# A change to a kernel

A Trainium2 kernel in raw Bass. Each change is traced through the code before it is run; then its result is given, and at the end why.

## The inputs

The reference program's inputs, by name, type and shape:

~~~text
x: float32 [8, 112, 256]
ctx_768: float32 [8, 375, 192]
L0_attn_W_in: float32 [256, 1160]
L0_attn_W_out: float32 [512, 256]
L0_attn_dt_bias: float32 [8]
L0_attn_A_log: float32 [8]
L0_attn_D_skip: float32 [8]
L0_attn_norm_weight: float32 [512]
L0_xattn_Wq: float32 [256, 1024]
L0_xattn_Wk: float32 [192, 1024]
L0_xattn_Wv: float32 [192, 1024]
L0_xattn_Wo: float32 [1024, 256]
L0_xattn_bo: float32 [256]
L0_ffn_Wg: float32 [256, 8]
L0_ffn_W1: float32 [8, 256, 512]
L0_ffn_W2: float32 [8, 512, 256]
L1_attn_wq: float32 [256, 64]
L1_attn_bq: float32 [64]
L1_attn_wqc: float32 [64, 128]
L1_attn_bqc: float32 [128]
L1_attn_wqr: float32 [256, 128]
L1_attn_bqr: float32 [128]
L1_attn_wkv: float32 [256, 64]
L1_attn_bkv: float32 [64]
L1_attn_wkr: float32 [256, 128]
L1_attn_bkr: float32 [128]
L1_attn_wkc: float32 [64, 128]
L1_attn_bkc: float32 [128]
L1_attn_wv: float32 [64, 256]
L1_attn_bv: float32 [256]
L1_attn_wo: float32 [256, 256]
L1_attn_bo: float32 [256]
L1_xattn_Wq: float32 [256, 1024]
L1_xattn_Wk: float32 [192, 1024]
L1_xattn_Wv: float32 [192, 1024]
L1_xattn_Wo: float32 [1024, 256]
L1_xattn_bo: float32 [256]
L1_ffn_base_w: float32 [256, 256]
L1_ffn_base_b: float32 [256]
L1_ffn_lora_A: float32 [256, 8]
L1_ffn_lora_B: float32 [8, 8, 256]
L1_ffn_router_w: float32 [8, 256]
L1_ffn_router_b: float32 [8]
~~~

## The kernel

This version passes the check below. Parts that the changes do not touch are left out, as marked.

~~~python
from contextlib import ExitStack
import numpy as np
import concourse.bass as bass
from concourse import mybir
F32 = mybir.dt.float32
F32R = mybir.dt.float32r
BF16 = mybir.dt.bfloat16
ALU = mybir.AluOpType
ACT = mybir.ActivationFunctionType
AX_X = mybir.AxisListType.X
EXP_LN = "natural_log_exp_and_others"
B, T, D = 8, 112, 256
N = B * T
S, DC = 375, 192
KD = D // 128
ST, SP_ = 3, S // 3
SE = S + 1
CB = DC - 128
EPS = 1e-5
# ... lines 20 to 24 left out
INNER = 1024
# ... lines 26 to 30 left out
C_ID = 0
# ... lines 32 to 56 left out
    inv = 1.0 / np.float32(10000.0) ** (np.arange(PAIRS, dtype=np.float32) / np.float32(PAIRS))
# ... lines 58 to 63 left out
def accumulate(pe, out, pairs):
    last = None
    for k, (lhs, rhs) in enumerate(pairs):
        last = pe.matmul(out, lhs, rhs, start=(k == 0), stop=(k == len(pairs) - 1))
    return last
# ... lines 69 to 73 left out
def wait_past(eng, sem, value):
    if not isinstance(value, int) or value > 0:
        eng.wait_ge(sem, value)
class Chain:
    def __init__(self, eng, sem, links):
        self.eng, self.sem, self.links, self.item, self.done = eng, sem, links, 0, links
    def start(self, item):
        assert self.done == self.links, f"{self.sem.name}: {self.done} links"
        self.item, self.done = item, 0
    def resume(self, item, done):
        self.item, self.done = item, done
    def link(self, ins):
        self.done += 1
        ins.then_inc(self.sem, 1)
        self.eng.wait_ge(self.sem, self.item * self.links + self.done)
# ... lines 89 to 108 left out
class Core:
    def __init__(self, nc, ctx):
        self.nc = nc
        self.phase_sems = []
        sb = lambda name, shape: ctx.enter_context(nc.sbuf_tensor(name, shape, F32))
        self.x = sb("x", [T, B, D])
        self.xt = sb("xt", [128, KD, N])
        self.const = sb("const", [128, C_END])
        self.rows = sb("rows", [T, R_END])
        self.bank = [ctx.enter_context(nc.psum_tensor(f"bank{k}", [128, 512], F32)) for k in range(8)]
        self.loaded = ctx.enter_context(nc.semaphore("const_loaded"))
        self.wq, self.wk, self.wv = sb("wq", [128, KD, INNER]), sb("wk", [128, 2, INNER]), sb("wv", [128, 2, INNER])
        self.wo, self.bo = sb("wo", [128, INNER // 128, D]), sb("bo", [T, D])
        self.xw_loaded = ctx.enter_context(nc.semaphore("cross_weights_loaded"))
# ... lines 123 to 128 left out
    def sem(self, name):
        self.phase_sems.append(self.nc.alloc_semaphore(name=name))
        return self.phase_sems[-1]
# ... lines 132 to 156 left out
    def load_lora_weights(self, sp, d):
        w = self.lora_w
        for at, end, n in ((0, D, "base_wt"), (D, D + E1, "router_wt"), (D + E1, W_LORA, "lora_a")):
            sp.dma_start(w[:, :, at:end], d[n].rearrange("(c p) n -> p c n", p=128)).then_inc(self.lora_loaded, 16)
        sp.dma_start(self.lora_bias[:, :], d["ffn_bias"]).then_inc(self.lora_loaded, 16)
        sp.dma_start(self.lora_b[:, :], d["lora_b"]).then_inc(self.lora_loaded, 16)
    def c(self, rows, start, width):
        return self.const[0:rows, start:start + width]
def project_time_and_gate(core, d, zs, dt, dta, cosine, sine):
    nc = core.nc
    bank = core.bank
    with ExitStack() as ctx:
        sb = lambda name, shape: ctx.enter_context(nc.sbuf_tensor(name, shape, F32))
# ... lines 170 to 181 left out
        angles_ready, act_chain, dve_chain = core.sem("angles_ready"), core.sem("p1_act"), core.sem("p1_dve")
# ... lines 183 to 265 left out
    bank = core.bank
    with ExitStack() as ctx:
        sb = lambda name, shape: ctx.enter_context(nc.sbuf_tensor(name, shape, F32))
        pair = lambda name, shape: [sb(f"{name}{p}", shape) for p in range(2)]
# ... lines 270 to 282 left out
        res, normed = sb("res", [T, D]), sb("normed", [T, D])
        stats, mv, rstd, pad = sb("stats", [T, 6]), sb("mv", [T, 2]), sb("rstd", [T, 1]), sb("pad", [T, 1])
        sem = lambda name: core.sem("ss_" + name)
# ... lines 286 to 289 left out
        turned, turned_copied = sem("turned"), sem("turned_copied")
        scores_ready, mix_ready, y_ready, y2_ready = sem("scores_ready"), sem("mix_ready"), sem("y_ready"), sem("y2_ready")
        yt_ready, yt_copied, rms_ready, out_ready = sem("yt_ready"), sem("yt_copied"), sem("rms_ready"), sem("out_ready")
        var_ready, rstd_ready, normed_ready, nt_ready, nt_copied = (
            sem("var_ready"), sem("rstd_ready"), sem("normed_ready"), sem("nt_ready"), sem("nt_copied"))
        front_chain, middle_chain, end_chain, act_chain = sem("dve_front"), sem("dve_middle"), sem("dve_end"), sem("act")
        with nc.Block() as block:
            @block.sync
            def _(sp):
                def load(i, p):
                    wait_past(sp, xs_ready, i - 1)
                    sp.dma_start(xt_in[p][:, :, :], d["xt_items"][i].rearrange("(c p) n -> p c n", p=128)).then_inc(x_loaded[p], 16)
                core.load_cross_weights(sp, d, 0)
                with sp.Fori(1, B // 2) as k:
                    load(2 * k, 0)
                    load(2 * k + 1, 1)
# ... lines 306 to 333 left out
                def scores(i):
                    pe.wait_ge(turned_copied, 2 * i + 2)
                    wait_past(pe, yt_copied, i)
                    for h in range(H0):
                        half = slice(h % 2 * NS, (h % 2 + 1) * NS)
                        last = pe.matmul(bank[7 * (1 - h % 2)][0:T, h // 2 * T:(h // 2 + 1) * T], rot_t[half, 0, h // 2, :],
                                         rot_t[half, 1, h // 2, :], start=True, stop=True)
                    last.then_inc(scores_ready, 1)
                def weigh(i, p):
                    pe.wait_ge(mix_ready, i + 1)
                    pe.wait_ge(xdt_ready, i + 1)
                    for h in range(H0):
                        last = pe.matmul(bank[5][0:T, h * P0:(h + 1) * P0], mix[:, h, :], xs_dt[p][:, h * P0:(h + 1) * P0],
                                         start=True, stop=True)
                    last.then_inc(y_ready, 1)
# ... lines 349 to 412 left out
                def copy_turned(i):
                    dve.wait_ge(turned, i + 1)
                    wait_past(dve, scores_ready, i)
                    dve.tensor_copy(rot_t[:, 1, :, :], bank[6][:, 0:4 * T].rearrange("n (m t) -> n m t", m=4)).then_inc(turned_copied, 1)
# ... lines 417 to 441 left out
                def normalize(i):
                    dve.wait_ge(rstd_ready, i + 1)
                    chain_e.link(dve.tensor_scalar(normed[:, :], res[:, :], mv[:, 0:1], rstd[:, :], ALU.subtract, ALU.mult))
                    dve.sem_inc(normed_ready, 1)
                    chain_e.link(dve.tensor_copy(core.x[:, i, :], normed[:, :]))
# ... lines 447 to 468 left out
                def copy_turned(i):
                    act.wait_ge(turned, i + 1)
                    wait_past(act, scores_ready, i)
                    act.copy(rot_t[:, 0, :, :], bank[5][:, 0:4 * T].rearrange("n (m t) -> n m t", m=4)).then_inc(turned_copied, 1)
# ... lines 473 to 502 left out
                def deviation(i):
                    act.wait_ge(var_ready, i + 1)
                    chain.link(act.activation(rstd[:, :], mv[:, 1:2], ACT.Ln))
                    chain.link(act.activation(rstd[:, :], rstd[:, :], ACT.Exp, scale=-0.5))
                    act.sem_inc(rstd_ready, 1)
# ... lines 508 to 539 left out
def cross_attention(core, d, layer):
    nc = core.nc
    G, DH = ((16, 64), (8, 128))[layer]
    PER = 128 // DH
    U = G // PER
    SCALE = DH ** -0.5
    M = INNER // 128
    HU = U // 2
    bank = core.bank
    RA, RB, OUT, NT = "ra", "rb", "out", "nt"
# ... lines 550 to 574 left out
        return next(n for b, n, kind, a in jobs(u, heads, front, tail) if kind == what)
# ... lines 576 to 580 left out
    with ExitStack() as ctx:
        sb = lambda name, shape: ctx.enter_context(nc.sbuf_tensor(f"x{layer}_{name}", shape, F32))
        sbr = lambda name, shape: ctx.enter_context(nc.sbuf_tensor(f"x{layer}_{name}", shape, F32R))
        pair = lambda name, shape: [sb(f"{name}{p}", shape) for p in range(2)]
        pair_r = lambda name, shape: [sbr(f"{name}{p}", shape) for p in range(2)]
        ctx_t = pair("ctx_t", [128, 2, SE])
        rest_high = sbr("rest_high", [128, SE])
        ctx_high, ctx_low, ctx_rest = pair_r("ctx_high", [128, SE]), pair_r("ctx_low", [128, SE]), pair_r("ctx_rest", [128, SE])
        w_high, w_low, w_rest, w_rest_low = (
            {n: sbr(f"w{n}_{part}", [128, INNER]) for n in "kv"} for part in ("high", "low", "rest", "rest_low"))
        kt, v, qt = pair("kt", [128, M, S]), pair("v", [SP_, ST, INNER]), pair("qt", [128, M, T])
        prob = pair("prob", [T, S])
        prob_t = [[sb(f"prob_t{p}{e}", [SP_, ST, T]) for e in range(PER)] for p in range(2)]
        negmax, total, inv = sb("negmax", [T, G]), sb("total", [T, G]), sb("inv", [T, INNER])
        inv_head = sb("inv_head", [T, G])
        r_sb, ot = pair("r_sb", [128, HU, T]), sb("ot", [128, M, T])
        res, normed = sb("res", [T, D]), sb("normed", [T, D])
        stats, mv, rstd, pad = sb("stats", [T, 6]), sb("mv", [T, 2]), sb("rstd", [T, 1]), sb("pad", [T, 1])
        sem = lambda name: core.sem(f"x{layer}_{name}")
        ctx_loaded = [sem("ctx_loaded0"), sem("ctx_loaded1")]
        job_ready, job_used = [sem("job_ready0"), sem("job_ready1")], [sem("job_used0"), sem("job_used1")]
        s_ready, max_ready, p_ready, pt_ready, pt_copied, pv_done = (
            sem("s_ready"), sem("max_ready"), sem("p_ready"), sem("pt_ready"), sem("pt_copied"), sem("pv_done"))
        inv_head_ready, inv_ready, ot_ready = sem("inv_head_ready"), sem("inv_ready"), sem("ot_ready")
        var_ready, rstd_ready, normed_ready = sem("var_ready"), sem("rstd_ready"), sem("normed_ready")
        dve_chain, act_chain = sem("dve"), sem("act")
        split_chain, split_done, w_rounded, w_split = sem("split_chain"), sem("split_done"), sem("w_rounded"), sem("w_split")
        bias_added = sem("bias_added")
        S_BANK = lambda u, e: bank[2 + (e if PER == 2 else u % 2)]
        T_BANK = lambda u, e: bank[4 + (e if PER == 2 else u % 2)]
# ... lines 611 to 623 left out
        with nc.Block() as block:
            @block.sync
            def _(sp):
                for i in range(B):
                    if i >= 2:
                        sp.wait_ge(split_done, i - 1)
                    sp.dma_start(ctx_t[i % 2][:, :, :], d["ctx_t"][i].rearrange("(c p) n -> p c n", p=128)).then_inc(ctx_loaded[i % 2], 16)
                if layer == 1:
                    core.load_lora_weights(sp, d)
# ... lines 633 to 670 left out
            def _(pe):
# ... lines 672 to 692 left out
                def weigh(i, u, p):
# ... lines 694 to 697 left out
                    at = u % HU * T
# ... lines 699 to 704 left out
                def job(i, p, b, n, kind, a):
                    q = 1 - p
                    heads, out = parts(i)[0], bank[b]
# ... lines 708 to 738 left out
                def round_(i, p):
                    heads, front, tail = parts(i)
# ... lines 741 to 757 left out
            def empty(eng, i, p, b, n, kind, a, copy):
                q, src = 1 - p, bank[b]
# ... lines 760 to 771 left out
            def _(dve):
                chain = Chain(dve, dve_chain, 5)
                def copy(out, in_, scale):
                    if scale is None:
                        return dve.tensor_copy(out, in_)
                    return dve.tensor_scalar(out, in_, scale, None, ALU.mult)
                def row_max(i, u):
                    for e in range(PER):
                        g = u * PER + e
                        if e == 0:
                            dve.wait_ge(s_ready, i * U + u + 1)
                        dve.tensor_reduce(negmax[:, g:g + 1], S_BANK(u, e)[0:T, 0:S], AX_X, ALU.max, negate=True).then_inc(max_ready, 1)
                def copy_turned(i, u):
                    for e in range(PER):
                        dve.wait_ge(pt_ready, (i * U + u) * PER + e + 1)
                        dve.tensor_copy(prob_t[u % 2][e][:, :, :], T_BANK(u, e)[0:SP_, 0:ST * T]
                                        .rearrange("s (k t) -> s k t", k=ST)).then_inc(pt_copied, 1)
# ... lines 789 to 792 left out
                def divide(i, half, n):
                    dve.wait_ge(pv_done, i * U + (half + 1) * HU)
                    dve.wait_ge(job_used[0], n)
                    dve.tensor_tensor(ot[:, half * HU:(half + 1) * HU, :], bank[6 + half][:, 0:HU * T].rearrange("d (m t) -> d m t", m=HU),
                                      r_sb[half][:, :, :], ALU.mult).then_inc(ot_ready, 1)
                def residual(i, n):
                    chain.start(i - 1)
                    dve.wait_ge(job_ready[1], n + 1)
                    dve.tensor_tensor(res[:, :], bank[1][0:T, 0:D], core.x[:, i - 1, :], ALU.add).then_inc(job_used[1], 1)
                    dve.wait_ge(job_used[1], n + 1)
# ... lines 803 to 806 left out
                    dve.sem_inc(var_ready, 1)
                def normalize(i):
                    dve.wait_ge(rstd_ready, i)
                    chain.link(dve.tensor_scalar(normed[:, :], res[:, :], mv[:, 0:1], rstd[:, :], ALU.subtract, ALU.mult))
                    dve.sem_inc(normed_ready, 1)
                    chain.link(dve.tensor_copy(core.x[:, i - 1, :], normed[:, :]))
                def round_(i, p):
                    heads, front, tail = parts(i)
                    for u in range(U):
# ... lines 816 to 829 left out
                        for b, n, kind, a in jobs(u, heads, front, tail):
                            if b == 1 and kind == OUT:
                                residual(i, before(i, 1) + n)
                            elif b == 1:
                                empty(dve, i, p, b, n, kind, a, copy).then_inc(job_used[1], 1)
# ... lines 835 to 838 left out
                for n, (name, w) in enumerate((("k", core.wk), ("v", core.wv))):
                    dve.wait_ge(w_rounded, n + 1)
                    dve.tensor_tensor(w_low[name][:, :], w[:, 0, :], w_high[name][:, :].bitcast(F32), ALU.subtract)
                    dve.tensor_tensor(w_rest_low[name][:, :], w[:, 1, :], w_rest[name][:, :].bitcast(F32),
                                      ALU.subtract).then_inc(w_split, 1)
                dve.wait_ge(bias_added, 1)
                rounds(dve, round_)
            @block.scalar
            def _(act):
                chain = Chain(act, act_chain, 1)
                def copy(out, in_, scale):
                    if scale is None:
                        return act.copy(out, in_)
                    return act.activation(out, in_, ACT.Copy, scale=scale)
                def exps(i, u):
                    for e in range(PER):
                        g = u * PER + e
                        act.wait_ge(max_ready, (i * U + u) * PER + e + 1)
                        act.activation(PROB(u, e)[:, :], S_BANK(u, e)[0:T, 0:S], ACT.Exp, bias=negmax[:, g:g + 1],
                                       accum_out=total[:, g:g + 1]).then_inc(p_ready, 1)
                def deviation(i):
                    chain.start(i - 1)
                    act.wait_ge(var_ready, i)
                    chain.link(act.activation(rstd[:, :], mv[:, 1:2], ACT.Ln))
                    act.activation(rstd[:, :], rstd[:, :], ACT.Exp, scale=-0.5).then_inc(rstd_ready, 1)
                def round_(i, p):
                    heads, front, tail = parts(i)
                    for u in range(U):
                        if heads:
                            if u + 1 < U:
                                exps(i, u + 1)
                            elif front:
                                exps(i + 1, 0)
                        if tail and u == U_OUT + 1:
                            deviation(i)
                        for b, n, kind, a in jobs(u, heads, front, tail):
                            if b == 0:
                                empty(act, i, p, b, n, kind, a, copy).then_inc(job_used[0], 1)
                    if front and not heads:
                        exps(i + 1, 0)
                act.preload_act_table_set(EXP_LN)
                act.wait_ge(core.xw_loaded, 80 * (layer + 1))
                for name, w in (("k", core.wk), ("v", core.wv)):
# ... lines 882 to 887 stand in the diff
    chain.link(dve.memset(pad[:, :], 0.0))
    for i in range(B):
        dve.bn_aggr(mv[:, i, :], stats[:, i, :])
    chain.link(dve.memset(pad[:, :], 0.0))
    dve.tensor_scalar(mv[:, :, 1:2], mv[:, :, 1:2], EPS, None, ALU.add).then_inc(ready, 1)
def mixture(core, d):
    nc = core.nc
    bank = core.bank
    HALF = N // 2
    HI = B // 2
    with ExitStack() as ctx:
        sb = lambda name, shape: ctx.enter_context(nc.sbuf_tensor("moe_" + name, shape, F32))
        sbr = lambda name, shape: ctx.enter_context(nc.sbuf_tensor("moe_" + name, shape, F32R))
        pair = lambda name, shape: [sb(f"{name}{p}", shape) for p in range(2)]
        pair_r = lambda name, shape: [sbr(f"{name}{p}", shape) for p in range(2)]
# ... lines 903 to 911 left out
        stats, mv, rstd, pad = sb("stats", [T, B, 6]), sb("mv", [T, B, 2]), sb("rstd", [T, B, 1]), sb("pad", [T, 1])
        sem = lambda name: core.sem("moe_" + name)
        wg_loaded, w_loaded = sem("wg_loaded"), [sem("w_loaded0"), sem("w_loaded1")]
        logits_ready, shifted_ready, e_ready = sem("logits_ready"), sem("shifted_ready"), sem("e_ready")
# ... lines 916 to 919 left out
        var_ready, rstd_ready, normed_ready, nt_ready = sem("var_ready"), sem("rstd_ready"), sem("normed_ready"), sem("nt_ready")
        dve_chain, act_chain = sem("dve"), sem("act")
# ... lines 922 to 931 left out
        with nc.Block() as block:
            @block.sync
            def _(sp):
# ... lines 935 to 946 left out
            def _(pe):
                def hidden(e, p, half):
                    for m in range(FM):
                        c = 2 * FM * e + FM * half + m
                        wait_past(pe, h_used, c - FM + 1)
                        rows, cols = slice(m * 128, (m + 1) * 128), slice(half * HALF, (half + 1) * HALF)
# ... lines 953 to 956 left out
                def outputs(e, p, half):
                    pe.wait_ge(low_done, 2 * FM * e + FM * (half + 1))
                    for b in range(HI // 2):
                        pe.wait_ge(y_used, HI * e + HI // 2 * half + b + 1)
# ... lines 961 to 984 left out
                ident = core.c(128, C_ID, 128)
                pe.wait_ge(normed_ready, 1)
                for b in range(B // 2):
                    for u in range(2):
                        for c in range(KD):
                            at = (u * KD + c) * T
# ... lines 991 to 993 left out
            def _(dve):
# ... lines 995 to 999 left out
                wide = lambda n: per[n][:, :].unsqueeze(2).broadcast_to([T, B, E0])
# ... lines 1001 to 1030 left out
                def add(e, half):
# ... lines 1032 to 1136 left out
    bank = core.bank
    W = W_LORA
    with ExitStack() as ctx:
        sb = lambda name, shape, dt=F32: ctx.enter_context(nc.sbuf_tensor("lora_" + name, shape, dt))
        w, bias, lora_b = core.lora_w, core.lora_bias, core.lora_b
# ... lines 1142 to 1144 left out
        top, total, inv = sb("top", [T, B]), sb("total", [T, B]), sb("inv", [T, B])
        gm, gm_t = sb("gm", [T, B, E1, RK]), sb("gm_t", [E1 * RK, B, T])
        stats, mv, rstd, pad = sb("stats", [T, B, 6]), sb("mv", [T, B, 2]), sb("rstd", [T, B, 1]), sb("pad", [T, 1])
        sem = lambda name: core.sem("lora_" + name)
        loaded, base_ready, shifted_ready, e_ready, gm_ready = (
            core.lora_loaded, sem("base_ready"), sem("shifted_ready"), sem("e_ready"), sem("gm_ready"))
        base_used, gmt_ready, gmt_copied, low_ready = sem("base_used"), sem("gmt_ready"), sem("gmt_copied"), sem("low_ready")
        var_ready, rstd_ready, out_ready, stored = sem("var_ready"), sem("rstd_ready"), sem("out_ready"), sem("stored")
        dve_chain, act_chain = sem("dve"), sem("act")
        with nc.Block() as block:
            @block.sync
            def _(sp):
                for i in range(B):
                    sp.wait_ge(out_ready, i + 1)
                    sp.dma_start(out[i], core.x[:, i, :]).then_inc(stored, 16)
                sp.wait_ge(stored, 16 * B)
# ... lines 1161 to 1227 left out
def latent_attention(core, d):
    nc = core.nc
    bank = core.bank
    HALF, HI = N // 2, B // 2
    AUG = HD1 + 1
    GB = 4
    NG = H1 // GB
    with ExitStack() as whole:
# ... lines 1236 to 1238 left out
        wv, wo, rows = core.la_wv, core.la_wo, core.la_rows
        sem = lambda name: core.sem("la_" + name)
# ... lines 1241 to 1303 left out
        with ExitStack() as ctx:
# ... lines 1305 to 1312 left out
            inv, o, ot = sb("inv", [T, H1, 1]), sb("o", [T, D]), sb("ot", [128, KD, T])
            res, normed = sb("res", [T, D]), sb("normed", [T, D])
            stats, mv, rstd, pad = sb("stats", [T, 6]), sb("mv", [T, 2]), sb("rstd", [T, 1]), sb("pad", [T, 1])
# ... lines 1316 to 1322 left out
            with nc.Block() as block:
# ... lines 1324 to 1341 left out
                def _(pe):
                    ident = core.c(128, C_ID, 128)
                    def scores(i, p, j):
                        if j == 0:
                            pe.wait_ge(sep_ready, i + 1)
                        wait_past(pe, s_used, NG * (i - 1) + j + 1 if not isinstance(i, int) or i else 0)
                        heads = slice(j % 2 * GB, (j % 2 + 1) * GB)
                        pe.matmul(bank[j][0:T, 0:GB * T], q[p][:, j // 2, :],
                                  k_sep[p][:, j // 2, heads, :].rearrange("d h t -> d (h t)"), start=True, stop=True).then_inc(s_ready, 1)
# ... lines 1351 to 1353 left out
                    def turn(i, j):
                        pe.wait_ge(e_done, NG * i + j + 1)
                        wait_past(pe, et_copied, NG * i + j - 1)
                        for hh in range(GB):
                            last = pe.transpose(bank[5 + j % 2][0:T, hh * T:(hh + 1) * T], prob[j % 2][:, hh, :], ident[0:T, 0:T])
                        last.then_inc(et_ready, 1)
                    def weigh(i, p, j):
# ... lines 1361 to 1408 left out
                def _(dve):
# ... lines 1410 to 1435 left out
                    def residual(i):
# ... lines 1437 to 1443 left out
                        dve.tensor_scalar(mv[:, 1:2], mv[:, 1:2], EPS, None, ALU.add).then_inc(var_ready, 1)
                    def normalize(i):
                        dve.wait_ge(rstd_ready, i + 1)
                        chain_e.link(dve.tensor_scalar(normed[:, :], res[:, :], mv[:, 0:1], rstd[:, :], ALU.subtract, ALU.mult))
                        dve.sem_inc(normed_ready, 1)
                        dve.tensor_copy(core.x[:, i, :], normed[:, :])
# ... lines 1450 to 1468 left out
                def _(act):
                    chain = Chain(act, act_chain, 1)
                    act.preload_act_table_set(EXP_LN)
                    def exps(i, j):
                        act.wait_ge(masked_ready, NG * i + j + 1)
                        wait_past(act, et_ready, NG * i + j - 1)
                        act.activation(prob[j % 2][:, :, :], masked[j % 2][:, :, :], ACT.Exp, scale=HD1 ** -0.5).then_inc(e_done, 1)
                    def copy_turned(i, j):
                        act.wait_ge(et_ready, NG * i + j + 1)
                        act.copy(prob_t[j % 2][:, :, :], bank[5 + j % 2][0:T, 0:GB * T].rearrange("s (h t) -> s h t", h=GB)).then_inc(et_copied, 1)
                    def copy_output(i):
                        act.wait_ge(ot_ready, i + 1)
                        wait_past(act, out_ready, i)
                        act.copy(ot[:, :, :], bank[4][:, 0:KD * T].rearrange("d (c t) -> d c t", c=KD)).then_inc(ot_copied, 1)
                    def deviation(i):
                        chain.start(i)
                        act.wait_ge(var_ready, i + 1)
                        chain.link(act.activation(rstd[:, :], mv[:, 1:2], ACT.Ln))
                        act.activation(rstd[:, :], rstd[:, :], ACT.Exp, scale=-0.5).then_inc(rstd_ready, 1)
                    def copy_state(i):
                        act.wait_ge(nt_ready, i + 1)
                        act.copy(core.xt[:, :, bass.ts(i, T)], bank[4][:, 0:KD * T].rearrange("d (c t) -> d c t", c=KD)).then_inc(nt_copied, 1)
# ... lines 1491 to 1506 left out
def build(nc, d, out):
    with ExitStack() as ctx:
        core = Core(nc, ctx)
        with ExitStack() as layer:
            sb = lambda name, shape: layer.enter_context(nc.sbuf_tensor(name, shape, F32))
            core.w_in = sb("w_in", [128, KD, W_IN])
            core.w_out, core.w_norm = sb("w_out", [128, 4, D]), sb("w_norm", [128, 4])
            core.xt_in = [sb("xt_in0", [128, KD, T]), sb("xt_in1", [128, KD, T])]
            core.item_loaded = [core.sem("ss_item_loaded0"), core.sem("ss_item_loaded1")]
            core.state_loaded = core.sem("ss_state_loaded")
            zs = sb("zs", [T, B, DI])
            dt, dta = sb("dt", [T, B, H0]), sb("dta", [T, B, H0])
            cosine, sine = sb("cosine", [T, B * H0, PAIRS]), sb("sine", [T, B * H0, PAIRS])
            project_time_and_gate(core, d, zs, dt, dta, cosine, sine)
            state_space(core, d, zs, dt, dta, cosine, sine)
        core.free_semaphores()
# ... lines 1523 to 1529 stand in the diff
    "L0_ffn_W2", "L1_attn_wq", "L1_attn_wqc", "L1_attn_wqr", "L1_attn_wkv", "L1_attn_wkr", "L1_attn_wkc", "L1_attn_wv",
    "L1_attn_wo", "L1_xattn_Wq", "L1_xattn_Wk", "L1_xattn_Wv", "L1_xattn_Wo",
]
def _layout(inputs):
    a = {n: np.ascontiguousarray(inputs[n]) for n in inputs}
    row = lambda n: np.broadcast_to(a[n].reshape(1, -1), (T, a[n].size))
    d = {n: a[n] for n in _AS_THEY_ARE}
    d["x"] = a["x"]
    d["xt"] = a["x"].reshape(N, D).T
    d["xt_items"] = a["x"].transpose(0, 2, 1)
    twice = lambda m, axis: np.concatenate([m, np.take(m, np.arange(128, DC), axis=axis)], axis=axis)
    d["ctx_t"] = np.pad(twice(a["ctx_768"].transpose(0, 2, 1), 1), ((0, 0), (0, 0), (0, SE - S)))
# ... lines 1542 to 1544 left out
    d["rows"] = np.concatenate([row("L0_attn_dt_bias"), row("L0_attn_A_log"), row("L0_attn_D_skip")], axis=1)
# ... lines 1546 to 1548 left out
    turned = lambda n: np.concatenate([a[n][..., R1 // 2:], a[n][..., :R1 // 2]], axis=-1)
# ... lines 1550 to 1570 left out
~~~

## The check

Each version is built for the chip and then run in the instruction-level simulator with its race detector on. The run must end, and the outputs must be finite and agree with the reference within bounds. A version can fail by a data race, a semaphore race, a deadlock, NaN or inf, wrong values, a read of memory that it has not written, or a refusal by the build. The simulator fills memory that was never written with NaN and refuses most reads of bytes that still belong to an earlier tile. The race detector takes semaphore waits and drains, with what follows from them, as order. Queue order serves between TensorE's matmuls and transposes, except in the row-tile case below; on another engine it does not order a compute instruction's write after an earlier compute instruction's read, whatever the distance. It also counts as data races, when nothing orders them, two engines on one PSUM bank and 32-partition quadrant, reads included; two matmuls from different row tiles of one tiling mode into one bank and quadrant; and two Pool instructions in which different Q7 cores both read or both write the same 16 partitions, the cores being counted from each operand's start partition. A wait on an engine's compute instruction covers its earlier compute instructions. Most reads of SBUF or PSUM bytes last written under another tensor's name are refused, padding included.

## Change 1, to the kernel above

~~~diff
--- before.py
+++ after.py
@@ -882,6 +882,382 @@
                     act.copy(w_high[name][:, :], w[:, 0, :])
                     act.copy(w_rest[name][:, :], w[:, 1, :]).then_inc(w_rounded, 1)
                 rounds(act, round_)
+def wide_cross_attention(core, d):
+    nc = core.nc
+    layer = 1
+    G, DH = 8, 128
+    J = G // 2
+    SCALE = DH ** -0.5
+    M = G + J
+    bank = core.bank
+    QUERY, CTX_MAIN, CTX_REST, OUT, NT = "query", "ctx_main", "ctx_rest", "out", "nt"
+    TURNS = [("q", c, g) for c in range(KD) for g in range(2)] + [("k", 0, 0), ("k", 0, 1), ("k", 1, 0)]
+    FOLDS = [(c, g) for c in range(KD) for g in range(2)] + [(c, 2) for c in range(KD)]
+    first = [("turn", *t) for t in TURNS] + [("fold_a", *f) for f in FOLDS] + [(QUERY, 0, a) for a in range(6)]
+    second = [("turn", "v", 0, 0), ("turn", "v", 0, 1), ("turn", "v", 1, 0)] + [("fold_b", n) for n in range(6)] + [(CTX_MAIN, 0), (CTX_REST, 0)]
+    def jobs(i, u, late):
+        if u in (0, 1, 3) and not late:
+            m, a = i // 2 + 1, i % 2 * 3 + (0, 1, None, 2)[u]
+            return [(QUERY, m, a)] if m < B // 2 and i < B else []
+        if u == 0 and late and i + 1 < B:
+            return [(CTX_REST, i + 1)]
+        if u == 1 and late and i + 1 < B:
+            return [(CTX_MAIN, i + 1)]
+        if u == 2 and late and i > 0:
+            return [(OUT, i - 1)]
+        if u == 3 and late and i > 0:
+            return [(NT, i - 1)]
+        return []
+    number = {}
+    for job_ in [j for i in range(B + 1) for u in range(J) for late in range(2) for j in jobs(i, u, late)]:
+        number[job_] = len(number)
+    PRE = len(first) + len(second)
+    HALF = PRE // 2
+    assert PRE % 2 == 0
+    def pre_at(job_):
+        return (first + second).index(job_)
+    with ExitStack() as ctx:
+        sb = lambda name, shape: ctx.enter_context(nc.sbuf_tensor(f"x{layer}_{name}", shape, F32))
+        pair = lambda name, shape: [sb(f"{name}{p}", shape) for p in range(2)]
+        wq_t, wk_t, wv_t = sb("wq_t", [128, G, D]), sb("wk_t", [128, G, DC]), sb("wv_t", [128, G, DC])
+        w_a, w_b = sb("w_a", [128, KD, M, 128]), sb("w_b", [128, M, D])
+        ctx_t, cn = pair("ctx_t", [128, 2, SE]), pair("cn", [SP_, ST, DC])
+        qt = pair("qt", [128, M, 2 * T])
+        prob = [pair(f"prob{p}_", [T, S]) for p in range(2)]
+        pt = pair("pt", [SP_, ST, J, T])
+        ot = sb("ot", [128, 3, J, T])
+        negmax, total, inv = sb("negmax", [T, G]), sb("total", [T, G]), sb("inv", [T, G])
+        res, normed = sb("res", [T, D]), sb("normed", [T, D])
+        stats, mv, rstd, pad = sb("stats", [T, 6]), sb("mv", [T, 2]), sb("rstd", [T, 1]), sb("pad", [T, 1])
+        sem = lambda name: core.sem(f"x{layer}_{name}")
+        ctx_loaded = [sem("ctx_loaded0"), sem("ctx_loaded1")]
+        pre_ready, pre_used = [sem("pre_ready0"), sem("pre_ready1")], [sem("pre_used0"), sem("pre_used1")]
+        job_ready, job_used = sem("job_ready"), sem("job_used")
+        s_ready, max_ready, e_ready, inv_ready, p_ready, pt_ready, pt_copied, pv_done = (
+            sem("s_ready"), sem("max_ready"), sem("e_ready"), sem("inv_ready"), sem("p_ready"), sem("pt_ready"),
+            sem("pt_copied"), sem("pv_done"))
+        ot_act, ot_dve = sem("ot_act"), sem("ot_dve")
+        var_ready, rstd_ready, normed_ready = sem("var_ready"), sem("rstd_ready"), sem("normed_ready")
+        dve_chain, act_chain, bias_added = sem("dve"), sem("act"), sem("bias_added")
+        JOB, S_BANK, T_BANK, U_BANK = bank[0], bank[1:3], bank[3:5], bank[5:8]
+        PRE_BANK = [bank[0], bank[7]]
+        with nc.Block() as block:
+            @block.sync
+            def _(sp):
+                for i in range(B):
+                    if i >= 2:
+                        sp.wait_ge(s_ready, (i - 1) * J)
+                    sp.dma_start(ctx_t[i % 2][:, :, :], d["ctx_t"][i].rearrange("(c p) n -> p c n", p=128)).then_inc(ctx_loaded[i % 2], 16)
+                core.load_lora_weights(sp, d)
+            @block.gpsimd
+            def _(pool):
+                pool.wait_ge(core.xw_loaded, 80 * (layer + 1))
+                pool.tensor_tensor(core.x[:, :, :], core.x[:, :, :], core.bo[:, :].unsqueeze(1).broadcast_to([T, B, D]),
+                                   ALU.add).then_inc(bias_added, 1)
+            @block.tensor
+            def _(pe):
+                ident = core.c(128, C_ID, 128)
+                def prepare(n, job_):
+                    out, kind = PRE_BANK[n % 2], job_[0]
+                    wait_past(pe, pre_used[n % 2], n // 2)
+                    if kind == "turn":
+                        _, name, c, g = job_
+                        w = dict(q=core.wq, k=core.wk, v=core.wv)[name]
+                        rows = 128 if name == "q" or c == 0 else CB
+                        for k in range(512 // rows):
+                            h = 4 * g + k
+                            last = pe.transpose(out[:, k * rows:(k + 1) * rows], w[0:rows, c, h * 128:(h + 1) * 128], ident[0:rows, 0:rows])
+                    elif kind == "fold_a":
+                        _, c, g = job_
+                        if c == 0 and g == 0:
+                            for b in range(2):
+                                pe.wait_ge(pre_used[b], (len(TURNS) + 1 - b) // 2)
+                        cols = slice(0, 128) if g < 2 else slice(128, DC)
+                        wide = cols.stop - cols.start
+                        for k in range(512 // wide):
+                            h = (4 * g + k) % G
+                            last = pe.matmul(out[:, k * wide:(k + 1) * wide], wq_t[:, h, c * 128:(c + 1) * 128], wk_t[:, h, cols],
+                                             start=True, stop=True)
+                    elif kind == "fold_b":
+                        if job_[1] == 0:
+                            for b in range(2):
+                                pe.wait_ge(pre_used[b], (pre_at(job_) + 1 - b) // 2)
+                        for k in range(2):
+                            at = 2 * job_[1] + k
+                            if at < G:
+                                last = pe.matmul(out[:, k * D:(k + 1) * D], wv_t[:, at, 0:128], core.wo[:, at, :], start=True, stop=True)
+                            else:
+                                for e in range(2):
+                                    h = 2 * (at - G) + e
+                                    last = pe.matmul(out[e * CB:(e + 1) * CB, k * D:(k + 1) * D], wv_t[:, h, 128:DC], core.wo[:, h, :],
+                                                     start=True, stop=True)
+                    else:
+                        if kind == QUERY and job_[2] == 0:
+                            for b in range(2):
+                                pe.wait_ge(pre_used[b], (n + 1 - b) // 2)
+                        if kind == CTX_MAIN:
+                            pe.wait_ge(ctx_loaded[0], 16)
+                        last = work(out, job_)
+                    last.then_inc(pre_ready[n % 2], 1)
+                def work(out, job_):
+                    kind, i = job_[0], job_[1]
+                    if kind == QUERY:
+                        for k in range(2):
+                            at = 2 * job_[2] + k
+                            last = accumulate(pe, out[:, k * 2 * T:(k + 1) * 2 * T], [
+                                (w_a[:, c, at, :], core.xt[:, c, 2 * i * T:(2 * i + 2) * T]) for c in range(KD)])
+                    elif kind == CTX_MAIN:
+                        for k in range(ST):
+                            last = pe.transpose(out[0:SP_, k * 128:(k + 1) * 128], ctx_t[i % 2][:, 0, k * SP_:(k + 1) * SP_], ident)
+                    elif kind == CTX_REST:
+                        for k in range(ST):
+                            last = pe.transpose(out[0:SP_, k * CB:(k + 1) * CB], ctx_t[i % 2][0:CB, 1, k * SP_:(k + 1) * SP_],
+                                                ident[0:CB, 0:CB])
+                    elif kind == OUT:
+                        last = accumulate(pe, out[0:T, 0:D], [
+                            (ot[:, e, j, :], w_b[:, 2 * j + e if e < 2 else G + j, :]) for e in range(3) for j in range(J)])
+                    else:
+                        for c in range(KD):
+                            last = pe.transpose(out[:, c * T:(c + 1) * T], normed[:, c * 128:(c + 1) * 128], ident[0:T, 0:T])
+                    return last
+                def job(job_):
+                    kind, i = job_[0], job_[1]
+                    if number[job_] == 0:
+                        pe.wait_ge(pre_used[0], HALF)
+                    else:
+                        pe.wait_ge(job_used, number[job_])
+                    if kind in (CTX_MAIN, CTX_REST):
+                        pe.wait_ge(ctx_loaded[i % 2], 16 * (i // 2 + 1))
+                    elif kind == OUT:
+                        pe.wait_ge(ot_act, 2 * i + 2)
+                        pe.wait_ge(ot_dve, 2 * i + 2)
+                    elif kind == NT:
+                        pe.wait_ge(normed_ready, i + 1)
+                    work(JOB, job_).then_inc(job_ready, 1)
+                def scores(i, j):
+                    q, c = qt[i // 2 % 2], ctx_t[i % 2]
+                    query = slice(i % 2 * T, (i % 2 + 1) * T)
+                    wait_past(pe, e_ready, (i * J + j) * 2)
+                    if j == 0:
+                        pe.wait_ge(ctx_loaded[i % 2], 16 * (i // 2 + 1))
+                        if i == 0:
+                            for b in range(2):
+                                pe.wait_ge(pre_used[b], (len(first) + 1 - b) // 2)
+                        elif i % 2 == 0:
+                            pe.wait_ge(job_used, number[(QUERY, i // 2, 4)] + 1)
+                    if j == 2 and i > 0 and i % 2 == 0:
+                        pe.wait_ge(job_used, number[(QUERY, i // 2, 5)] + 1)
+                    for e in range(2):
+                        pe.matmul(S_BANK[e][0:T, 0:S], q[:, 2 * j + e, query], c[:, 0, 0:S], start=True, stop=False)
+                    for e in range(2):
+                        rows = slice(e * CB, (e + 1) * CB)
+                        last = pe.matmul(S_BANK[e][0:T, 0:S], q[rows, G + j, query], c[rows, 1, 0:S], start=False, stop=True)
+                    last.then_inc(s_ready, 1)
+                def turn(i, j):
+                    w = i * J + j
+                    wait_past(pe, pt_copied, 2 * w)
+                    for e in range(2):
+                        pe.wait_ge(p_ready, 2 * w + e + 1)
+                        for k in range(ST):
+                            last = pe.transpose(T_BANK[e][0:SP_, k * T:(k + 1) * T], prob[w % 2][e][:, k * SP_:(k + 1) * SP_], ident[0:T, 0:T])
+                        last.then_inc(pt_ready, 1)
+                def weigh(i, half):
+                    pe.wait_ge(pt_copied, 2 * (i * J + 2 * half + 2))
+                    wait_past(pe, ot_act, 2 * i + half)
+                    wait_past(pe, ot_dve, 2 * i + half)
+                    if i == 0:
+                        for b in range(2):
+                            pe.wait_ge(pre_used[b], HALF)
+                    elif half == 0:
+                        pe.wait_ge(job_used, number[(CTX_MAIN, i)] + 1)
+                    cols, heads, c = slice(half * 2 * T, (half + 1) * 2 * T), slice(2 * half, 2 * half + 2), cn[i % 2]
+                    turned = lambda e, k: pt[e][:, k, heads, :].rearrange("s j t -> s (j t)")
+                    for e in range(2):
+                        accumulate(pe, U_BANK[e][:, cols], [(c[:, k, 0:128], turned(e, k)) for k in range(ST)])
+                    for k in range(ST):
+                        for e in range(2):
+                            last = pe.matmul(U_BANK[2][e * CB:(e + 1) * CB, cols], c[:, k, 128:DC], turned(e, k),
+                                             start=(k == 0), stop=(k == ST - 1))
+                    last.then_inc(pv_done, 1)
+                pe.wait_ge(core.xw_loaded, 80 * (layer + 1))
+                for n, job_ in enumerate(first):
+                    prepare(n, job_)
+                scores(0, 0)
+                for n, job_ in enumerate(second):
+                    prepare(len(first) + n, job_)
+                for i in range(B + 1):
+                    for u in range(J):
+                        if i < B and u + 1 < J:
+                            scores(i, u + 1)
+                        elif i + 1 < B and u + 1 == J:
+                            scores(i + 1, 0)
+                        for job_ in jobs(i, u, 0):
+                            job(job_)
+                        if i < B:
+                            turn(i, u)
+                        if u == 0 and i > 0:
+                            weigh(i - 1, 1)
+                        if u == 2 and i < B:
+                            weigh(i, 0)
+                        for job_ in jobs(i, u, 1):
+                            job(job_)
+            def empty(job_, src, copy):
+                kind, i = job_[0], job_[1]
+                if kind == "turn":
+                    _, name, c, g = job_
+                    w = dict(q=wq_t, k=wk_t, v=wv_t)[name]
+                    if name == "q":
+                        return copy(w[:, 4 * g:4 * g + 4, c * 128:(c + 1) * 128], src[:, :].rearrange("n (h d) -> n h d", h=4), None)
+                    if c == 0:
+                        return copy(w[:, 4 * g:4 * g + 4, 0:128], src[:, :].rearrange("n (h d) -> n h d", h=4), None)
+                    return copy(w[:, :, 128:DC], src[:, :].rearrange("n (h d) -> n h d", h=G), None)
+                if kind == "fold_a":
+                    _, c, g = job_
+                    return copy(w_a[:, c, 4 * g:4 * g + 4, :], src[:, :].rearrange("d (m n) -> d m n", m=4), SCALE)
+                if kind == "fold_b":
+                    return copy(w_b[:, 2 * i:2 * i + 2, :], src[:, :].rearrange("d (m n) -> d m n", m=2), None)
+                if kind == QUERY:
+                    a = job_[2]
+                    return copy(qt[i % 2][:, 2 * a:2 * a + 2, :], src[:, 0:4 * T].rearrange("d (m t) -> d m t", m=2), None)
+                if kind == CTX_MAIN:
+                    return copy(cn[i % 2][:, :, 0:128], src[0:SP_, 0:ST * 128].rearrange("s (k d) -> s k d", k=ST), None)
+                if kind == CTX_REST:
+                    return copy(cn[i % 2][:, :, 128:DC], src[0:SP_, 0:ST * CB].rearrange("s (k d) -> s k d", k=ST), None)
+                assert kind == NT
+                return copy(core.xt[:, :, bass.ts(i, T)], src[:, 0:2 * T].rearrange("d (c t) -> d c t", c=KD), None)
+            def following(i, u):
+                if u + 1 < J:
+                    return (i, u + 1) if i < B else None
+                return (i + 1, 0) if i + 1 < B else None
+            @block.vector
+            def _(dve):
+                chain = Chain(dve, dve_chain, 5)
+                def copy(out, in_, scale):
+                    if scale is None:
+                        return dve.tensor_copy(out, in_)
+                    return dve.tensor_scalar(out, in_, scale, None, ALU.mult)
+                def row_max(i, j):
+                    dve.wait_ge(s_ready, i * J + j + 1)
+                    for e in range(2):
+                        g = 2 * j + e
+                        dve.tensor_reduce(negmax[:, g:g + 1], S_BANK[e][0:T, 0:S], AX_X, ALU.max, negate=True).then_inc(max_ready, 1)
+                def copy_turned(i, j):
+                    for e in range(2):
+                        dve.wait_ge(pt_ready, 2 * (i * J + j) + e + 1)
+                        dve.tensor_copy(pt[e][:, :, j, :], T_BANK[e][0:SP_, 0:ST * T].rearrange("s (k t) -> s k t", k=ST)).then_inc(pt_copied, 1)
+                def normalize_heads(i, j):
+                    w = i * J + j
+                    dve.wait_ge(e_ready, 2 * w + 2)
+                    dve.reciprocal(inv[:, 2 * j:2 * j + 2], total[:, 2 * j:2 * j + 2]).then_inc(inv_ready, 1)
+                    dve.wait_ge(inv_ready, w + 1)
+                    for e in range(2):
+                        g = 2 * j + e
+                        dve.tensor_scalar(prob[w % 2][e][:, :], prob[w % 2][e][:, :], inv[:, g:g + 1], None, ALU.mult).then_inc(p_ready, 1)
+                def collect(i, half):
+                    cols = slice(half * 2 * T, (half + 1) * 2 * T)
+                    dve.wait_ge(pv_done, 2 * i + half + 1)
+                    if i > 0 and half == 0:
+                        dve.wait_ge(job_ready, number[(OUT, i - 1)] + 1)
+                    dve.tensor_copy(ot[:, 1, 2 * half:2 * half + 2, :], U_BANK[1][:, cols].rearrange("d (j t) -> d j t", j=2)).then_inc(ot_dve, 1)
+                def residual(i):
+                    chain.start(i)
+                    n = number[(OUT, i)]
+                    dve.wait_ge(job_ready, n + 1)
+                    dve.tensor_tensor(res[:, :], JOB[0:T, 0:D], core.x[:, i, :], ALU.add).then_inc(job_used, 1)
+                    dve.wait_ge(job_used, n + 1)
+                    chain.link(dve.bn_stats(stats[:, :], res[:, :]))
+                    dve.memset(pad[:, :], 0.0)
+                    chain.link(dve.bn_aggr(mv[:, :], stats[:, :]))
+                    chain.link(dve.tensor_scalar(mv[:, 1:2], mv[:, 1:2], EPS, None, ALU.add))
+                    dve.sem_inc(var_ready, 1)
+                def normalize(i):
+                    dve.wait_ge(rstd_ready, i + 1)
+                    chain.link(dve.tensor_scalar(normed[:, :], res[:, :], mv[:, 0:1], rstd[:, :], ALU.subtract, ALU.mult))
+                    dve.sem_inc(normed_ready, 1)
+                    chain.link(dve.tensor_copy(core.x[:, i, :], normed[:, :]))
+                def prepared(n, job_):
+                    if n % 2 == 1:
+                        dve.wait_ge(pre_ready[1], n // 2 + 1)
+                        empty(job_, PRE_BANK[1], copy).then_inc(pre_used[1], 1)
+                for n, job_ in enumerate(first):
+                    prepared(n, job_)
+                row_max(0, 0)
+                dve.wait_ge(bias_added, 1)
+                for n, job_ in enumerate(second):
+                    prepared(len(first) + n, job_)
+                normalize_heads(0, 0)
+                for i in range(B + 1):
+                    for u in range(J):
+                        after = following(i, u)
+                        if after:
+                            row_max(*after)
+                        if i < B:
+                            copy_turned(i, u)
+                        if u == 0 and i > 0:
+                            collect(i - 1, 1)
+                        if u == 3 and i > 0:
+                            normalize(i - 1)
+                        if after:
+                            normalize_heads(*after)
+                        if u == 2 and i > 0:
+                            residual(i - 1)
+                        if u == 2 and i < B:
+                            collect(i, 0)
+            @block.scalar
+            def _(act):
+                chain = Chain(act, act_chain, 1)
+                def copy(out, in_, scale):
+                    if scale is None:
+                        return act.copy(out, in_)
+                    return act.activation(out, in_, ACT.Copy, scale=scale)
+                def exps(i, j):
+                    w = i * J + j
+                    for e in range(2):
+                        g = 2 * j + e
+                        act.wait_ge(max_ready, 2 * w + e + 1)
+                        act.activation(prob[w % 2][e][:, :], S_BANK[e][0:T, 0:S], ACT.Exp, bias=negmax[:, g:g + 1],
+                                       accum_out=total[:, g:g + 1]).then_inc(e_ready, 1)
+                def collect(i, half):
+                    cols = slice(half * 2 * T, (half + 1) * 2 * T)
+                    act.wait_ge(pv_done, 2 * i + half + 1)
+                    if i > 0 and half == 0:
+                        act.wait_ge(job_ready, number[(OUT, i - 1)] + 1)
+                    act.copy(ot[:, 0, 2 * half:2 * half + 2, :], U_BANK[0][:, cols].rearrange("d (j t) -> d j t", j=2))
+                    act.copy(ot[:, 2, 2 * half:2 * half + 2, :], U_BANK[2][:, cols].rearrange("d (j t) -> d j t", j=2)).then_inc(ot_act, 1)
+                def deviation(i):
+                    chain.start(i)
+                    act.wait_ge(var_ready, i + 1)
+                    chain.link(act.activation(rstd[:, :], mv[:, 1:2], ACT.Ln))
+                    act.activation(rstd[:, :], rstd[:, :], ACT.Exp, scale=-0.5).then_inc(rstd_ready, 1)
+                def prepared(n, job_):
+                    if n % 2 == 0:
+                        act.wait_ge(pre_ready[0], n // 2 + 1)
+                        empty(job_, PRE_BANK[0], copy).then_inc(pre_used[0], 1)
+                def drain(job_):
+                    act.wait_ge(job_ready, number[job_] + 1)
+                    empty(job_, JOB, copy).then_inc(job_used, 1)
+                act.preload_act_table_set(EXP_LN)
+                for n, job_ in enumerate(first):
+                    prepared(n, job_)
+                exps(0, 0)
+                for n, job_ in enumerate(second):
+                    prepared(len(first) + n, job_)
+                for i in range(B + 1):
+                    for u in range(J):
+                        after = following(i, u)
+                        if after:
+                            exps(*after)
+                        for job_ in jobs(i, u, 0):
+                            drain(job_)
+                        if u == 0 and i > 0:
+                            collect(i - 1, 1)
+                        if u == 2 and i < B:
+                            collect(i, 0)
+                        if u == 2 and i > 0:
+                            deviation(i - 1)
+                        if u != 2:
+                            for job_ in jobs(i, u, 1):
+                                drain(job_)
 def norm_statistics(dve, chain, core, mv, stats, pad, ready):
     for i in range(B):
         dve.bn_stats(stats[:, i, :], core.x[:, i, :])
@@ -1523,7 +1899,7 @@
         cross_attention(core, d, 0)
         mixture(core, d)
         latent_attention(core, d)
-        cross_attention(core, d, 1)
+        wide_cross_attention(core, d)
         low_rank_experts(core, d, out)
 _AS_THEY_ARE = [
     "L0_attn_W_in", "L0_attn_W_out", "L0_xattn_Wq", "L0_xattn_Wk", "L0_xattn_Wv", "L0_xattn_Wo", "L0_ffn_Wg", "L0_ffn_W1",
~~~

### Trace

1. The diff, in order.
- Hunk 1 adds `wide_cross_attention`: weight turns and folds through banks 0 and 7 (`pre_ready`, `pre_used`), jobs through bank 0 (`job_ready`, `job_used`), scores in banks 1-2, turned probabilities in 3-4, weighted context in 5-7, then the residual, norm, `core.x` and `core.xt`.
- Hunk 2 calls it instead of `cross_attention(core, d, 1)`.

2. Counts. `first` holds 7 turns, 6 folds and 6 queries, 19 in all; `second` holds 3 + 6 + 2 = 11. PRE = 30 and HALF = 15, so the assert holds. Job n uses bank 0 (ScalarE) for even n and bank 7 (VectorE) for odd n. `wait_past(pe, pre_used[n % 2], n // 2)` asks for exactly the earlier jobs of that bank.

3. Does each fold wait for its turned weights? At n=7, `(len(TURNS) + 1 - b) // 2` gives 4 and 3; jobs 0-6 contain 4 even and 3 odd. At n=13 the query wait gives 7 and 6, which covers all of `w_a`. At n=22 `fold_b` gives 11 and 11, which covers `wv_t`. `scores(0, 0)` asks for 10 and 9, all 19 jobs. Each count is exact.

4. Shapes and meaning. `fold_a` with g=2 has wide 64, eight heads, two per 128-column slot: `w_a[:, c, 8 + j, :]` holds heads 2j and 2j+1. The query output then has head 2j+1's rest on rows 64-127. `scores` takes `q[rows, G + j, query]` with `c[rows, 1, 0:S]`; `twice` in `_layout` repeats context rows 128-191 there, so the operands agree. `fold_b` for at >= 8 puts head 2j+e on rows e*64, matching `U_BANK[2][e * CB:...]` and `w_b[:, G + j, :]` in OUT. `SCALE` enters once, in `fold_a`. All 512 columns are written for turns and folds; queries read 448 written columns.

5. PSUM groups. Do the `start` flags spoil a neighbour? `U_BANK[2]` interleaves e=0 (quadrants 0-1) with e=1 (quadrants 2-3). The Trainium skill's PSUM page states that `first_mm` clears bits per bank and written quadrants, so the groups are independent. Half 1 clears only bits; half 0's data is finished. In `scores`, the row tiles at 0 and 64 write different banks, and the full-array matmul before them is another tiling mode. No pair of row tiles of one mode meets in a bank.

6. Score pipeline, w = 4i + j. `scores(w)` waits `e_ready` 2w, meaning both exps of w-1; each exp waited `max_ready`, so both readers of banks 1-2 are done. One `s_ready` on the last matmul covers the earlier ones, since the Trainium skill's TensorE page says matmuls complete in program order. `exps` on bank e waits `max_ready` 2w+e+1, so VectorE is off that bank.

7. Can `exps(w)` overwrite `prob[w % 2]` too early? Its max came from `scores(w)`, issued at trip w-1, after `turn(w-2)` at trip w-2. The turn had waited for `p_ready`. `inv` and `total` are reused one item later; `e_ready` there follows `max_ready` from a VectorE instruction after the old readers, so the write-after-read is ordered by semaphore. `inv_ready` orders the new reciprocal before its use.

8. Buffers `pt`, `cn`, `ot`. `copy_turned(i+1, 0)` needs `turn(i+1, 0)`, issued after `weigh(i, 0)`; slots 2-3 are rewritten only after `turn(i+1, 2)`, behind `weigh(i, 1)` at u=0. CTX_REST(i+1) is issued after `weigh(i-1, 1)`, the last reader of that `cn`. `collect(i, 0)` waits for OUT(i-1) on both engines before rewriting `ot`. `weigh` waits `ot_act` and `ot_dve` at 2i + half, covering all three U banks.

9. Query tiles. For item 2, `scores(2, 0)` waits for a=4, which writes slots 8-9; j=0,1 need 0-3 and 8-9. j=2 waits for a=5, slots 10-11. QUERY(2, 0) reuses `qt[0]` in round 2, after `scores(1, 3)` in round 1. The queries read `xt` items 2m and up, at least i+1 in round i, while NT writes item i-1: disjoint columns.

10. Is `job_used` a semaphore race, incremented by ScalarE and by `residual` on VectorE? Job n waits `job_used` n before it is issued, and its increment follows its `job_ready`, so only one increment is outstanding. The first job instead waits 15 on `pre_used[0]`, every bank-0 preparation. Bank 7 is likewise freed by HALF on both semaphores in `weigh(0, 0)`.

11. Deadlock, middle trip i=3.
- At u=2, TensorE runs `scores(3,3)`, `turn(3,2)`, `weigh(3,0)`, OUT(2). ScalarE runs `exps(3,3)`, the collect that waits for OUT(2), then `deviation(2)`. VectorE runs max, copies, `normalize_heads(3,3)`, `residual(2)`, collect. None of these feeds an earlier wait.
- At u=3, `scores(4,0)` needs QUERY(2,4), drained at u=1; QUERY(2,5) needs the residual's increment, already queued; NT(2) needs `normalize(2)`.
- At i=8, `following` returns None; OUT(7) and NT(7) remain, and every engine visits them.

12. Loads and the norm. The load into `ctx_t[i % 2]` waits `s_ready` (i-1)*4, every score of item i-2; its context transposes were issued earlier. The chain has three links in `residual` and two in `normalize`, equal to 5, so `start` accepts. `normed` is rewritten only after OUT(i), issued behind NT(i-1). `rstd` and `mv` are rewritten behind `var_ready` and the normalize links.

13. Space and legality. New scratch is about 101 KB per partition against about 124 KB in the replaced call; 24 semaphores against 25. GpSimd touches SBUF only. Outputs fit one bank. How layer 1's weights enter `core.wk` lies in left-out lines, but only rows 0-63 of chunk 1 are used.

14. Weighing. No certain or schedule-dependent fault emerged. The riskiest access is the in-place `prob` tile under four engines' turns, closed by `wait_past(pe, e_ready, (i * J + j) * 2)` with TensorE issue order; next is the full-array then row-tile accumulation in `S_BANK`. The forecast is a pass.

Verdict before the run: it passes the check (chance of passing: 80 in 100).

### Result

The version passed the check. It also gave the right result on a Trainium2 chip.

## Why change 1 passed

A near version failed with a data race:

~~~text
PsumBankConflict: PSUM bank conflict (core 0): PE WRITE(bank0) and the earlier Activation READ(bank0) both use PSUM bank 0, partitions 0-31, and nothing orders them: the earlier instruction is Activation instruction #626 and engine PE is only synchronized with Activation instructions through #625.
Prior Instruction I-8133 : ACT TensorCopy wait:S[x1_pre_ready0]>=15 out=[dt.float32@x1_cn0_set:[[576, 125], [192, 3], [1, 128]]] in=[dt.float32@bank0_set:[[512, 125], [1, 384]]]  update:S[x1_pre_used0]++1
[cut]
~~~

From that version to this one:

~~~diff
--- before.py
+++ after.py
@@ -948,5 +948,4 @@
                     if i >= 2:
                         sp.wait_ge(s_ready, (i - 1) * J)
-                        sp.wait_ge(job_ready, number[(CTX_MAIN, i - 2)] + 1 if i > 2 else 0 + 1)
                     sp.dma_start(ctx_t[i % 2][:, :, :], d["ctx_t"][i].rearrange("(c p) n -> p c n", p=128)).then_inc(ctx_loaded[i % 2], 16)
                 core.load_lora_weights(sp, d)
@@ -1024,5 +1023,8 @@
                 def job(job_):
                     kind, i = job_[0], job_[1]
-                    wait_past(pe, job_used, number[job_])
+                    if number[job_] == 0:
+                        pe.wait_ge(pre_used[0], HALF)
+                    else:
+                        pe.wait_ge(job_used, number[job_])
                     if kind in (CTX_MAIN, CTX_REST):
                         pe.wait_ge(ctx_loaded[i % 2], 16 * (i // 2 + 1))
@@ -1043,5 +1045,7 @@
                                 pe.wait_ge(pre_used[b], (len(first) + 1 - b) // 2)
                         elif i % 2 == 0:
-                            pe.wait_ge(job_used, number[(QUERY, i // 2, 5)] + 1)
+                            pe.wait_ge(job_used, number[(QUERY, i // 2, 4)] + 1)
+                    if j == 2 and i > 0 and i % 2 == 0:
+                        pe.wait_ge(job_used, number[(QUERY, i // 2, 5)] + 1)
                     for e in range(2):
                         pe.matmul(S_BANK[e][0:T, 0:S], q[:, 2 * j + e, query], c[:, 0, 0:S], start=True, stop=False)
@@ -1060,6 +1064,6 @@
                 def weigh(i, half):
                     pe.wait_ge(pt_copied, 2 * (i * J + 2 * half + 2))
-                    wait_past(pe, ot_act, 2 * (i - 1) + half + 1)
-                    wait_past(pe, ot_dve, 2 * (i - 1) + half + 1)
+                    wait_past(pe, ot_act, 2 * i + half)
+                    wait_past(pe, ot_dve, 2 * i + half)
                     if i == 0:
                         for b in range(2):
~~~

The place where it could most easily break is the handover of bank 0 from the preparations to the main loop. Preparation n=28, `(CTX_MAIN, 0)`, goes to `PRE_BANK[0]`, which is `bank[0]`, the same bank as `JOB`. ScalarE empties it into `cn[0]`. The first main-loop job, number 0, is `(QUERY, 1, 0)`, and its drain increments a different semaphore, `job_used`.

The near version had `wait_past(pe, job_used, number[job_])`. For number 0 that helper emits no wait. TensorE's last bank-0 wait was then `pre_used[0]` at 14, taken before preparation 28. The message shows the reader left open: the ACT copy from bank 0 into `x1_cn0`, waiting for `x1_pre_ready0` at 15, instruction #626, with TensorE synchronized only through #625. The TensorE writer is not named; it is likely the matmul of job 0.

This version has `pe.wait_ge(pre_used[0], HALF)` for that job. HALF is 15, and the even n from 0 to 28 are exactly 15, so the wait includes that copy. The wait in `weigh(0, 0)` comes only at u=2, too late for a job at u=0. That reads count as conflicts per bank and quadrant comes from the check and message; the Trainium skill's PSUM page states the same hazard.

The trace in hindsight. Step 10 decided it: "The first job instead waits 15 on `pre_used[0]`, every bank-0 preparation" is the line whose absence broke the near version, and the count is right.

Step 14 is false in "the in-place `prob` tile under four engines' turns". Three engines touch it: ScalarE in `exps`, VectorE in `normalize_heads`, TensorE in `turn`. The `e_ready` line named there frees banks 1 and 2; `prob` is kept by `turn(w-2)` preceding `scores(w)`, with `p_ready`, `s_ready` and `max_ready`, as step 7 has it.

The other recounted numbers stand, including 101,496 bytes against 124,192 and 24 semaphores against 25. Step 13 left the loading of `core.wk` open because those lines are left out; the pass and the correct chip result settle it for this version.

To carry over. Where a change hands one PSUM bank from a set-up phase to a loop with another semaphore, check that the loop's first write waits for the last set-up read, since a `wait_past` at 0 waits for none.
